# A change to a kernel

A Trainium2 kernel in raw Bass. Each change is traced through the code before it is run; then its result is given, and at the end why.

## The inputs

From the reference program:

~~~python
kernel_name = 'mk_sandwich_d1_jaxref_r8_cc53a6'
~~~

The reference program's inputs, by name, type and shape:

~~~text
L0_attn_x: float32 [1, 1024, 256]
L0_attn_w_norm: float32 [256]
L0_attn_W_in: float32 [1552, 256]
L0_attn_w_conv: float32 [512, 1, 4]
L0_attn_dt_bias: float32 [16]
L0_attn_A_log: float32 [16]
L0_attn_W_h2i: float32 [512, 16]
L0_attn_W_out: float32 [256, 512]
L0_ffn_gate_w: float32 [64, 256]
L0_ffn_e_bias: float32 [64]
L0_ffn_w1: float32 [64, 128, 256]
L0_ffn_w2: float32 [64, 256, 128]
L0_ffn_shared_up_w: float32 [512, 256]
L0_ffn_shared_down_w: float32 [256, 512]
~~~

## The kernel

This version passes the check below. Parts that the changes do not touch are left out, as marked.

~~~python
from contextlib import ExitStack
import numpy as np
import concourse.bass as bass
from concourse import mybir
P = 128
T, D = 1024, 256
NT = T // P
KD = D // P
DI, H, N, TAPS = 512, 16, 16, 4
CI = DI // P
HN = H * N
R = HN // P
HT = T // 2
HI = NT // 2
GT = 2
NGR = NT // GT
E, CAP, TOPK, NG, TOPG = 64, 64, 6, 8, 4
GE = E // NG
EI = 128
SHW = 512
SC = SHW // P
H2I = ((0, 1, 4, 5), (4, 5, 6, 7))
PAIRS = E // 2
RING = 8
LN_EPS, RMS_EPS, SCALE = 1e-5, 1.1920929e-07, 2.5
BIG = 1e30
ROW = D + E
WARM = 17
CHUNKS = [(h, c) for h in range(2) for c in range(CI)]
POOL_CONV = [(0, CI - 1), (1, CI - 1)]
HOTS = 4
F32 = mybir.dt.float32
F32R = mybir.dt.float32r
BF16 = mybir.dt.bfloat16
U32 = mybir.dt.uint32
ALU = mybir.AluOpType
ACT = mybir.ActivationFunctionType
AX_X = mybir.AxisListType.X
DT0, XI0, B0, C0, Z0 = 0, R, R + CI, 2 * R + CI, 3 * R + CI
NPROJ = Z0 + CI
WP = 2
NWP = NPROJ // WP
C_ID = 0
C_SEL = C_ID + P
C_TRI = C_SEL + P // 2
C_KEY = C_TRI + P
C_PAIR = C_KEY + NT
C_PAR = C_PAIR + PAIRS
C_SIDE = C_PAR + 2
NCONST = C_SIDE + 2
def constants():
    c = np.zeros((P, NCONST), np.float32)
    p = np.arange(P)
    c[:, C_ID:C_ID + P] = np.eye(P)
    c[:, C_SEL:C_SEL + P // 2] = (p[:, None] // (DI // H) == np.arange(P // 2)[None, :] // N) / (DI // H)
    c[:, C_TRI:C_TRI + P] = p[:, None] < p[None, :]
    c[:, C_KEY:C_KEY + NT] = T - (p[:, None] + P * np.arange(NT)[None, :])
    c[:, C_SIDE:C_SIDE + 2] = (p[:, None] // CAP) == np.arange(2)[None, :]
    e = p % E
    c[:, C_PAIR:C_PAIR + PAIRS] = (e[:, None] // 2) == np.arange(PAIRS)[None, :]
    c[:, C_PAR:C_PAR + 2] = (e[:, None] % 2) == np.arange(2)[None, :]
    return c
def program(nc, x, consts, w_in, chan, w_h2i, w_out, gate_w, e_bias, w_exp, w_su, w_sd, out):
    xf_dram = nc.dram_tensor("xf_rows", [T, ROW], F32, kind="Internal").ap()
# ... lines 65 to 67 left out
    with ExitStack() as ctx:
        def sb(name, shape, dt=F32):
            return ctx.enter_context(nc.sbuf_tensor(name, shape, dt))
        def sem(name):
            return ctx.enter_context(nc.semaphore(name))
        cst = sb("cst", [P, NCONST])
        ident = cst[:, C_ID:C_ID + P]
        ones_b = sb("ones_b", [P, P], BF16)
        tri_b = sb("tri_b", [P, P], BF16)
        with nc.sbuf_tensor("cv_sb", [P, CI, T], F32) as cv_sb:
            pass
        hot = sb("hot", [P, HOTS, T], F32R)
        x_sb = sb("x_sb", [P, NT, D])
        xl_sb = sb("xl_sb", [P, NT, D])
        xn_sb = sb("xn_sb", [P, NT, D])
        with nc.sbuf_tensor("xT_high", [P, KD, T], F32R) as xT_high:
            pass
        xT_sb = sb("xT_sb", [P, KD, T])
        xT_low = sb("xT_low", [P, KD, T], F32R)
        xi_sb = sb("xi_sb", [P, CI, TAPS - 1 + T])
        sz_sb = sb("sz_sb", [P, CI, T])
        b_sb = sb("b_sb", [P, R, T])
        c_sb = sb("c_sb", [P, R, T])
        sp_sb = sb("sp_sb", [P, R, T])
        dt_sb = sb("dt_sb", [P, R, T])
        da_sb = sb("da_sb", [P, R, T])
        w_high = sb("w_high", [P, KD, NPROJ * P], F32R)
        wh_sb = sb("wh_sb", [P, R, DI])
        wo_sb = sb("wo_sb", [P, CI, D])
        gw_sb = sb("gw_sb", [P, KD, E])
        eb_sb = sb("eb_sb", [P, E])
        su_sb = sb("su_sb", [P, KD, SHW])
        sd_sb = sb("sd_sb", [P, SC, D])
        ch_sb = sb("ch_sb", [P, CI * TAPS + KD + 2 * R])
        taps = ch_sb[:, 0:CI * TAPS].rearrange("p (c k) -> p c k", k=TAPS)
        w_norm = ch_sb[:, CI * TAPS:CI * TAPS + KD]
        dt_bias = ch_sb[:, CI * TAPS + KD:CI * TAPS + KD + R]
        a_log = ch_sb[:, CI * TAPS + KD + R:CI * TAPS + KD + 2 * R]
        neg_a = sb("neg_a", [P, R])
        with nc.sbuf_tensor("w_full", [P, KD, NPROJ * P], F32) as w_full:
            with nc.sbuf_tensor("w_low", [P, KD, NPROJ * P], F32R) as w_low:
                pass
        ring = sb("ring", [P, RING, 2, 2 * D])
        conv_part = sb("conv_part", [P, 2, HT])
        st = sb("st", [P, NT, 6])
        mv = sb("mv", [P, NT, 2])
        var = sb("var", [P, NT])
        rstd = sb("rstd", [P, NT])
        nmr = sb("nmr", [P, NT])
        msq = sb("msq", [P, NT])
        rms = sb("rms", [P, NT])
        both = sb("both", [P, NT])
        nmb = sb("nmb", [P, NT])
# ... lines 121 to 131 left out
        b_flat = b_sb[:, :, :].rearrange("p r t -> p (r t)")
        token_no = c_sb[:, 1, :]
        score = sp_flat[:, 0:512].rearrange("p (i e) -> p i e", e=E)
        biased = sp_flat[:, 512:1024].rearrange("p (i e) -> p i e", e=E)
        NE, NR = HI * E, NT * NG
# ... lines 137 to 141 left out
        picked = da_flat[:, 1024:1536].rearrange("p (i e) -> p i e", e=E)
        keyt = da_flat[:, 1536:2048].rearrange("p (i h e) -> p i h e", i=HI, h=2)
        masked = b_flat[:, 0:NT * (E + 2)].rearrange("p (i e) -> p i e", e=E + 2)
        masked2 = b_flat[:, 544:544 + NT * (E + 2)].rearrange("p (i e) -> p i e", e=E + 2)
        top8 = b_flat[:, 1100:1100 + 8 * NT].rearrange("p (i k) -> p i k", k=8)
        work = b_flat[:, 1300:1300 + HT]
        c_flat = c_sb[:, :, :].rearrange("p r t -> p (r t)")
        lists = c_flat[:, 0:CAP]
        ltab = c_flat[:, 64:192].rearrange("p (b c) -> p b c", b=2)
        tokf = c_flat[:, 192:192 + PAIRS]
        sel_b = sb("sel_b", [P, NT, E], BF16)
        wsum = sb("wsum", [P, NT])
        norm = sb("norm", [P, NT])
        tok_u = sb("tok_u", [P, PAIRS], U32)
        y_parts = sb("y_parts", [P, 2, 2, D], F32R)
        gate_s = sb("gate_s", [P, RING])
        gate2 = sb("gate2", [P, RING, 2])
        bank = [ctx.enter_context(nc.psum_tensor(f"bank{n}", [P, 512], F32)) for n in range(8)]
        total = [bank[4 + i // 2][:, D * (i % 2):D * (i % 2 + 1)] for i in range(NT)]
        def rows(buf):
            return [buf[:, i, :] for i in range(NT)]
        x_loaded = [sem(f"x_loaded{g}") for g in range(NGR)]
        cst_loaded = sem("cst_loaded")
        win_loaded = [sem(f"win_loaded{p}") for p in range(NWP)]
        w_high_ready = sem("w_high_ready")
        w_low_ready = sem("w_low_ready")
        ch_loaded = sem("ch_loaded")
        wh_loaded = sem("wh_loaded")
        wo_loaded = sem("wo_loaded")
        gw_loaded = sem("gw_loaded")
        eb_loaded = sem("eb_loaded")
# ... lines 173 to 183 left out
        xT_in_psum = sem("xT_in_psum")
        xT_high_ready = sem("xT_high_ready")
        xT_low_ready = sem("xT_low_ready")
        proj_done = sem("proj_done")
        dt_read = sem("dt_read")
        xi_ready = sem("xi_ready")
        conv_ready = sem("conv_ready")
        conv_pool_ready = sem("conv_pool_ready")
        pool_link = sem("pool_link")
        xs_ready = sem("xs_ready")
        abs_ready = sem("abs_ready")
        sp_ready = sem("sp_ready")
        dt_ready = sem("dt_ready")
        da_ready = sem("da_ready")
        b_ready = sem("b_ready")
        c_ready = sem("c_ready")
        z_ready = sem("z_ready")
        mean_done = sem("mean_done")
        mean_read = sem("mean_read")
        hc_ready = sem("hc_ready")
        h2i_done = sem("h2i_done")
        gated_ready = sem("gated_ready")
        mix_done = sem("mix_done")
        mix_read = sem("mix_read")
# ... lines 208 to 246 left out
        def load_slot(sp, s, j):
            sp.dma_start(ring[:, s, :, :].rearrange("p b n -> p (b n)"), w_exp[j, :, :]).then_inc(ring_loaded[s], 16)
        @block.sync
        def _(sp):
            w_v = w_in.rearrange("(k p) n -> p k n", p=P)
            for g in range(NGR):
# ... lines 253 to 256 left out
                for p in {1: (0, 1, 2), 3: range(3, NWP)}.get(g, ()):
                    cols = slice(WP * P * p, WP * P * (p + 1))
                    sp.dma_start(w_full[:, :, cols], w_v[:, :, cols]).then_inc(win_loaded[p], 16)
            sp.dma_start(wh_sb[:], w_h2i.rearrange("(r p) n -> p r n", p=P)).then_inc(wh_loaded, 16)
            sp.dma_start(wo_sb[:], w_out.rearrange("(c p) n -> p c n", p=P)).then_inc(wo_loaded, 16)
            sp.dma_start(gw_sb[:], gate_w.rearrange("(k p) n -> p k n", p=P)).then_inc(gw_loaded, 16)
            sp.dma_start(eb_sb[:], e_bias).then_inc(eb_loaded, 16)
# ... lines 264 to 268 left out
            for h in range(2):
                sp.wait_ge(xf_ready, HI * (h + 1))
                sp.dma_start(xf_v[:, HI * h:HI * (h + 1), 0:D], xn_sb[:, HI * h:HI * (h + 1), :]).then_inc(xf_stored, 16)
            sp.wait_ge(gates_ready, 1)
            sp.dma_start(xf_v[:, :, D:ROW], picked).then_inc(xf_stored, 16)
            with sp.Fori(0, PAIRS // RING - 1) as it:
                for q in range(RING):
                    sp.wait_ge(down_done, it * RING + (q + 1))
# ... lines 277 to 285 left out
            sp.wait_ge(out_stored, 16 * NGR)
        @block.gpsimd
        def _(pool):
            g = nc.gpsimd
            g.memset(xi_sb[:, :, 0:TAPS - 1], 0.0).then_inc(pads_zeroed, 1)
            g.memset(ones_b[:], 1.0).then_inc(consts_b, 1)
            pool.wait_ge(cst_loaded, 16)
            g.tensor_copy(tri_b[:], cst[:, C_TRI:C_TRI + P]).then_inc(consts_b, 1)
            for p in range(NWP):
                cols = slice(WP * P * p, WP * P * (p + 1))
                pool.wait_ge(win_loaded[p], 16)
                pool.wait_ge(w_high_ready, p + 1)
                g.tensor_tensor(out=w_low[:, :, cols], in0=w_full[:, :, cols], in1=w_high[:, :, cols].bitcast(F32),
                                op=ALU.subtract).then_inc(w_low_ready, 1)
            for i in range(NT):
                pool.wait_ge(nmr_ready, i // HI + 1)
                g.tensor_scalar(xl_sb[:, i, :], x_sb[:, i, :], rstd[:, i:i + 1], nmr[:, i:i + 1], ALU.mult, ALU.add)\
                    .then_inc(ln_ready, 1)
            steps = 0
            for h, c in POOL_CONV:
                pool.wait_ge(xi_ready, CI * h + c + 1)
                s = slice(HT * h, HT * (h + 1))
                def product(k, dst):
                    return g.tensor_scalar(dst, xi_sb[:, c, HT * h + k:HT * h + k + HT], taps[:, c, k:k + 1], None, ALU.mult)
                product(0, cv_sb[:, c, s])
                for k in range(1, TAPS):
                    product(k, conv_part[:, k % 2, :]).then_inc(pool_link, 1)
                    steps += 1
                    pool.wait_ge(pool_link, steps)
                    g.tensor_tensor(out=cv_sb[:, c, s], in0=cv_sb[:, c, s], in1=conv_part[:, k % 2, :], op=ALU.add)\
                        .then_inc(pool_link if k < TAPS - 1 else conv_pool_ready, 1)
                    steps += k < TAPS - 1
            for g in range(NGR):
                pool.wait_ge(ln_ready, NT + GT * (g + 1))
                gs = slice(GT * g, GT * (g + 1))
                nc.gpsimd.tensor_tensor(out=x_sb[:, gs, :], in0=x_sb[:, gs, :], in1=xl_sb[:, gs, :], op=ALU.add)\
                    .then_inc(x1_ready, 1)
            pool.wait_ge(h2i_done, 2 * CI)
            nc.gpsimd.iota(token_no, pattern=[[1, T]], base=0, channel_multiplier=0,
                           allow_small_or_imprecise_dtypes=True).then_inc(token_no_ready, 1)
            pool.wait_ge(tok_ready, 1)
            pool.wait_ge(xf_stored, 48)
            for j in range(PAIRS):
                if j >= RING:
                    pool.wait_ge(gT_done, j - RING + 1)
                    pool.wait_ge(gate_ready, j - RING + 1)
                pool.indirect_dma_start(out=xg[:, j % RING, :], out_offset=None, in_=xf_dram,
                                        in_offset=bass.IndirectOffsetOnAxis(ap=tok_u[:, j:j + 1], axis=0))\
                    .then_inc(gathered[j % RING], 16)
            for g in range(NGR - 1):
                pool.wait_ge(ln_ready, 2 * NT + GT * (g + 1))
                gs = slice(GT * g, GT * (g + 1))
                nc.gpsimd.tensor_tensor(out=x_sb[:, gs, :], in0=x_sb[:, gs, :], in1=xl_sb[:, gs, :], op=ALU.add)\
                    .then_inc(fin_ready, 1)
        @block.scalar
        def _(act):
            a = nc.scalar
            links = [0]
            def link(ins):
                links[0] += 1
                ins.then_inc(act_link, 1)
                act.wait_ge(act_link, links[0])
            roots = [0]
            a.preload_act_table(ACT.Sqrt)
            def root(src, s):
                roots[0] += 1
                act.wait_ge(var_ready, roots[0])
                a.activation(std[:, s], src[:, s], ACT.Sqrt).then_inc(std_ready, 1)
            def group(g):
                return slice(GT * g, GT * (g + 1))
            def half(h):
                return slice(HI * h, HI * (h + 1))
            def normalise(dst, src, g, n, ready):
                act.wait_ge(nmr_ready, n)
                for i in range(GT * g, GT * (g + 1)):
                    a.activation(dst[:, i, :], src[i], ACT.Identity, bias=nmr[:, i:i + 1],
                                 scale=rstd[:, i:i + 1]).then_inc(ready, 1)
            def x_high(h):
                for k in range(KD):
                    act.wait_ge(xT_in_psum, KD * h + k + 1)
                    a.activation(xT_high[:, k, HT * h:HT * (h + 1)], bank[KD * h + k][:], ACT.Copy,
                                 scale=w_norm[:, k:k + 1]).then_inc(xT_high_ready, 1)
            def weights_high(first, last):
                for p in range(first, last):
                    cols = slice(WP * P * p, WP * P * (p + 1))
                    act.wait_ge(win_loaded[p], 16)
                    a.activation(w_high[:, :, cols], w_full[:, :, cols], ACT.Copy).then_inc(w_high_ready, 1)
            root(var, half(0))
            weights_high(0, 1)
            root(msq, half(0))
            weights_high(1, 3)
            act.wait_ge(ch_loaded, 16)
            x_high(0)
            weights_high(3, NWP)
# ... lines 380 to 384 left out
            def dt_abs(h):
                s = slice(HT * h, HT * (h + 1))
                for r in range(R):
                    act.wait_ge(dt_read, R * h + r + 1)
                    a.activation(sp_sb[:, r, s], bank[4 + (NPROJ * h + DT0 + r) % 4][:], ACT.Abs,
                                 bias=dt_bias[:, r:r + 1]).then_inc(abs_ready, 1)
            def log_term(h):
                s = slice(HT * h, HT * (h + 1))
                for r in range(R):
                    act.wait_ge(abs_ready, R * h + r + 1)
                    link(a.activation(sp_sb[:, r, s], sp_sb[:, r, s], ACT.Exp, scale=-1.0))
                for r in range(R):
                    a.activation(sp_sb[:, r, s], sp_sb[:, r, s], ACT.Ln, bias=1.0).then_inc(sp_ready, 1)
            def decay(h):
                s = slice(HT * h, HT * (h + 1))
                for r in range(R):
                    act.wait_ge(dt_ready, R * h + r + 1)
                    a.activation(da_sb[:, r, s], dt_sb[:, r, s], ACT.Exp, scale=neg_a[:, r:r + 1]).then_inc(da_ready, 1)
            def leave(h, m, dst, ready, func=ACT.Copy):
                n = NPROJ * h + m
                act.wait_ge(proj_done, n + 1)
                a.activation(dst, bank[4 + n % 4][:], func).then_inc(ready, 1)
            for h in range(2):
                s = slice(HT * h, HT * (h + 1))
                if h:
                    a.preload_act_table_set("natural_log_exp_and_others")
                dt_abs(h)
                if h:
                    log_term(h)
                for c in range(CI):
                    leave(h, XI0 + c, xi_sb[:, c, TAPS - 1 + HT * h:TAPS - 1 + HT * (h + 1)], xi_ready)
                if h == 0:
                    log_term(h)
                for r in range(R):
                    leave(h, B0 + r, b_sb[:, r, s], b_ready)
                if h == 0:
                    x_high(1)
                for r in range(R):
                    leave(h, C0 + r, c_sb[:, r, s], c_ready)
                decay(h)
                for r in range(R):
                    for c in (2 * r, 2 * r + 1):
                        if (h, c) in POOL_CONV:
                            act.wait_ge(conv_pool_ready, POOL_CONV.index((h, c)) + 1)
                        else:
                            act.wait_ge(conv_ready, sum((h, c) not in POOL_CONV for h, c in CHUNKS[:CI * h + c + 1]))
                        a.activation(cv_sb[:, c, s], cv_sb[:, c, s], ACT.Silu).then_inc(xs_ready, 1)
                    for c in (2 * r, 2 * r + 1):
                        leave(h, Z0 + c, sz_sb[:, c, s], z_ready, ACT.Silu)
            def shared_hidden(first, last):
                for n in range(first, last):
                    m, h = n % SC, n // SC
                    act.wait_ge(up_s_done, n + 1)
                    dst = hs_sb[:, m, HT * h:HT * (h + 1)]
                    a.activation(dst, bank[4 + n % 4][:], ACT.Relu).then_inc(up_s_read, 1)
                    act.wait_ge(up_s_read, n + 1)
                    a.activation(dst, dst, ACT.Square).then_inc(hs_ready, 1)
            def leave_transposed(h, first):
                for k in range(KD):
                    act.wait_ge(xfT_in_psum, KD * h + k + 1)
                    a.activation(xT_sb[:, k, HT * h:HT * (h + 1)], bank[first + k][:], ACT.Copy).then_inc(xfT_ready, 1)
            def score_half(h, b):
                act.wait_ge(logits_done, h + 1)
                a.activation(score[:, HI * h:HI * (h + 1), :], bank[b][:, 0:HI * E].rearrange("p (i e) -> p i e", e=E),
                             ACT.Sigmoid).then_inc(score_ready, 1)
            for h in range(2):
                ga, gb = 2 * h, 2 * h + 1
                n = 2 + 2 * ga
                root(var, group(ga))
                normalise(xl_sb, rows(xn_sb), ga, n + 1, ln_ready)
                root(var, group(gb))
                root(var, group(ga))
                normalise(xl_sb, rows(xn_sb), gb, n + 2, ln_ready)
                normalise(xn_sb, rows(x_sb), ga, n + 3, xf_ready)
                root(var, group(gb))
                normalise(xn_sb, rows(x_sb), gb, n + 4, xf_ready)
                if h == 0:
                    leave_transposed(0, 4)
            a.preload_act_table(ACT.Sigmoid)
            score_half(0, 3)
            leave_transposed(1, 0)
            shared_hidden(0, 1)
            score_half(1, 2)
            shared_hidden(1, 2 * SC)
            def hidden_out(q, j):
                act.wait_ge(hT_done, j + 1)
                a.activation(hT[:, q % 2, :], bank[3][:, 0:P], ACT.Copy).then_inc(hT_ready, 1)
            def y_high(q, j):
                act.wait_ge(down_done, j + 1)
                act.wait_ge(gate_ready, j + 1)
                if not (type(j) is int and j < 2):
                    act.wait_ge(added, j - 1)
                a.activation(y_parts[:, q % 2, 0, :], bank[1][:, 0:D], ACT.Copy, scale=gate_s[:, q:q + 1])\
                    .then_inc(y_high_ready, 1)
            def expert_steps(it):
                for q in range(RING):
                    act.wait_ge(gT_done, it * RING + (q + 1))
                    a.activation(xgT[:, q % 2, :], bank[0][:, 0:D], ACT.Copy).then_inc(gT_ready, 1)
                    if q > 1 or type(it) is not int:
                        hidden_out((q - 2) % RING, it * RING + (q - 2))
                    if q > 2 or type(it) is not int:
                        y_high((q - 3) % RING, it * RING + (q - 3))
                    act.wait_ge(up_done, it * RING + (q + 1))
                    a.activation(hr[:, q % 2, :], bank[2][:, 0:EI], ACT.Relu).then_inc(relu_ready, 1)
            expert_steps(0)
            with act.Fori(1, PAIRS // RING) as it:
                expert_steps(it)
            for n in range(PAIRS, PAIRS + 3):
# ... lines 493 to 502 left out
        def _(dve):
            v = nc.vector
            links = [0]
            def link(ins):
                links[0] += 1
                ins.then_inc(dve_link, 1)
                dve.wait_ge(dve_link, links[0])
            def stats(buf, g):
                tiles = range(GT * g, GT * (g + 1))
                for i in tiles:
                    ins = v.bn_stats(st[:, i, :], buf[i])
                link(ins)
                for i in tiles:
                    ins = v.bn_aggr(mv[:, i, :], st[:, i, :])
                link(ins)
                s = slice(GT * g, GT * (g + 1))
                v.tensor_scalar(var[:, s], mv[:, s, 1], LN_EPS, None, ALU.add).then_inc(var_ready, 1)
            roots = [0]
            def shift(g):
                s = slice(GT * g, GT * (g + 1))
                roots[0] += 1
                dve.wait_ge(std_ready, roots[0])
                link(v.reciprocal(rstd[:, s], std[:, s]))
                v.scalar_tensor_tensor(out=nmr[:, s], in0=mv[:, s, 0], scalar=-1.0, in1=rstd[:, s],
                                       op0=ALU.mult, op1=ALU.mult).then_inc(nmr_ready, 1)
            def step_size(h):
                s = slice(HT * h, HT * (h + 1))
                for r in range(R):
                    n = NPROJ * h + DT0 + r
                    dve.wait_ge(proj_done, n + 1)
                    v.tensor_scalar(dt_sb[:, r, s], bank[4 + n % 4][:], dt_bias[:, r:r + 1], 0.0, ALU.add, ALU.max)\
                        .then_inc(dt_read, 1)
# ... lines 535 to 564 left out
            def x_low(h):
                for k in range(KD):
                    dve.wait_ge(xT_high_ready, KD * h + k + 1)
                    t = slice(HT * h, HT * (h + 1))
                    v.scalar_tensor_tensor(out=xT_low[:, k, t], in0=bank[KD * h + k][:], scalar=w_norm[:, k:k + 1],
                                           in1=xT_high[:, k, t].bitcast(F32), op0=ALU.mult, op1=ALU.subtract)\
                        .then_inc(xT_low_ready, 1)
            norm_half(0)
            dve.wait_ge(ch_loaded, 16)
            x_low(0)
            norm_half(1)
            def convolve(h, c):
                s = slice(HT * h, HT * (h + 1))
                dve.wait_ge(xi_ready, CI * h + c + 1)
                link(v.tensor_scalar(cv_sb[:, c, s], xi_sb[:, c, HT * h:HT * h + HT], taps[:, c, 0:1], None, ALU.mult))
                for k in range(1, TAPS):
                    ins = v.scalar_tensor_tensor(out=cv_sb[:, c, s], in0=xi_sb[:, c, HT * h + k:HT * h + k + HT],
                                                 scalar=taps[:, c, k:k + 1], in1=cv_sb[:, c, s],
                                                 op0=ALU.mult, op1=ALU.add)
                    if k < TAPS - 1:
                        link(ins)
                    else:
                        ins.then_inc(conv_ready, 1)
            def scan(h, r):
                s = slice(HT * h, HT * (h + 1))
                dve.wait_ge(dt_ready, R * h + r + 1)
                dve.wait_ge(da_ready, R * h + r + 1)
                dve.wait_ge(mean_done, R * h + r + 1)
                v.tensor_tensor(dt_sb[:, r, s], bank[R * h + r][:], dt_sb[:, r, s], ALU.mult).then_inc(mean_read, 1)
                dve.wait_ge(mean_read, R * h + r + 1)
                dve.wait_ge(b_ready, R * h + r + 1)
                link(v.tensor_tensor(b_sb[:, r, s], dt_sb[:, r, s], b_sb[:, r, s], ALU.mult))
                first = 0.0 if h == 0 else sp_sb[:, r, HT - 1:HT]
                link(v.tensor_tensor_scan(sp_sb[:, r, s], da_sb[:, r, s], b_sb[:, r, s], first, ALU.mult, ALU.add))
                dve.wait_ge(c_ready, R * h + r + 1)
                v.tensor_tensor(c_sb[:, r, s], sp_sb[:, r, s], c_sb[:, r, s], ALU.mult).then_inc(hc_ready, 1)
            def finish_dt(h):
                s = slice(HT * h, HT * (h + 1))
                for r in range(R):
                    dve.wait_ge(sp_ready, R * h + r + 1)
                    dve.wait_ge(dt_read, R * h + r + 1)
                    v.tensor_tensor(dt_sb[:, r, s], dt_sb[:, r, s], sp_sb[:, r, s], ALU.add).then_inc(dt_ready, 1)
            dve.wait_ge(pads_zeroed, 1)
            convolve(0, 0)
            convolve(0, 1)
            finish_dt(0)
            x_low(1)
            convolve(0, 2)
            step_size(1)
            scan(0, 0)
            convolve(1, 0)
            finish_dt(1)
            scan(0, 1)
            for c in range(1, CI - 1):
                convolve(1, c)
            def gate(h, first, last):
                s = slice(HT * h, HT * (h + 1))
                for c in range(first, last):
                    dve.wait_ge(h2i_done, CI * h + c + 1)
                    dve.wait_ge(z_ready, CI * h + c + 1)
                    v.tensor_tensor(cv_sb[:, c, s], bank[H2I[h][c]][:], sz_sb[:, c, s], ALU.mult).then_inc(gated_ready, 1)
            def mixed(g):
                for i in range(GT * g, GT * (g + 1)):
                    dve.wait_ge(mix_done, i + 1)
                    v.tensor_tensor(xn_sb[:, i, :], bank[i % HI][:, 0:D], xl_sb[:, i, :], ALU.add)\
                        .then_inc(mix_read, 1)
                dve.wait_ge(mix_read, GT * (g + 1))
                stats(rows(xn_sb), g)
            def x1_stats(g):
                dve.wait_ge(x1_ready, g + 1)
                stats(rows(x_sb), g)
            def layer_norms(h):
                ga, gb = 2 * h, 2 * h + 1
                mixed(ga)
                shift(ga)
                mixed(gb)
                x1_stats(ga)
                shift(gb)
                shift(ga)
                if h == 0:
                    gate(1, 0, 2)
                x1_stats(gb)
                shift(gb)
            def flat(ap):
                return ap.rearrange("p i e -> p (i e)")
            def merge(first, low_first, last, low_last, hi, tmp, lo, sec):
                v.tensor_tensor(hi, first, last, ALU.max)
                v.tensor_tensor(tmp, first, last, ALU.min)
                link(v.tensor_tensor(lo, low_first, low_last, ALU.max))
                link(v.tensor_tensor(sec, tmp, lo, ALU.max))
            def score_groups(h):
                s = slice(HI * h, HI * (h + 1))
                dve.wait_ge(score_ready, h + 1)
                link(v.tensor_tensor(biased[:, s, :], score[:, s, :], eb_sb[:].unsqueeze(1).to_broadcast([P, HI, E]),
                                     ALU.add))
                grp = flat(biased[:, s, :]).rearrange("p (g m) -> p g m", m=GE)
                v.tensor_tensor(t4[0], grp[:, :, 0:4], grp[:, :, 4:8], ALU.max)
                link(v.tensor_tensor(t4[1], grp[:, :, 0:4], grp[:, :, 4:8], ALU.min))
                merge(t4[0][:, :, 0:2], t4[1][:, :, 0:2], t4[0][:, :, 2:4], t4[1][:, :, 2:4],
                      t2[0], t2[1], t2[2], t2[3])
                merge(t2[0][:, :, 0], t2[3][:, :, 0], t2[0][:, :, 1], t2[3][:, :, 1], g1[0], g1[1], g1[2], g1[3])
                link(v.tensor_tensor(flat(gs[:, s, :]), g1[0], g1[3], ALU.add))
# ... lines 667 to 687 left out
                link(ins)
                v.tensor_tensor(sel_b[:], masked[:, :, 0:E], masked2[:, :, 0:E], ALU.not_equal)\
                    .then_inc(sel_ready, 1)
                dve.wait_ge(sel_ready, 1)
                link(v.tensor_tensor(picked, score, sel_b[:], ALU.mult))
                link(v.tensor_reduce(wsum[:], picked, AX_X, ALU.add))
            gate(0, 0, 2)
            scan(1, 0)
            gate(0, 2, CI)
            scan(1, 1)
            dve.wait_ge(ln_ready, NT)
            layer_norms(0)
            gate(1, 2, CI)
            layer_norms(1)
            dve.wait_ge(eb_loaded, 16)
            score_groups(0)
            score_groups(1)
            route()
            link(v.tensor_scalar(wsum[:], wsum[:], 1e-20, None, ALU.add))
            link(v.reciprocal(norm[:], wsum[:]))
# ... lines 708 to 710 left out
            keep_h = biased.rearrange("p (h i) e -> p i h e", h=2)
            key_h = cst[:, C_KEY:C_KEY + NT].rearrange("p (h i) -> p i h", h=2).unsqueeze(3).to_broadcast([P, HI, 2, E])
            v.tensor_tensor(keyt, keep_h, key_h, ALU.mult).then_inc(keyt_ready, 1)
            v.scalar_tensor_tensor(out=picked, in0=picked, scalar=SCALE,
# ... lines 715 to 731 left out
            def y_low(q, j):
                dve.wait_ge(y_high_ready, j + 1)
                v.scalar_tensor_tensor(out=y_parts[:, q % 2, 1, :], in0=bank[1][:, 0:D], scalar=gate_s[:, q:q + 1],
                                       in1=y_parts[:, q % 2, 0, :].bitcast(F32), op0=ALU.mult, op1=ALU.subtract)\
                    .then_inc(y_low_ready, 1)
            def expert_steps(it):
# ... lines 738 to 765 left out
            last = slice(GT * (NGR - 1), NT)
            v.tensor_tensor(x_sb[:, last, :], x_sb[:, last, :], xl_sb[:, last, :], ALU.add).then_inc(fin_last, 1)
        @block.tensor
        def _(pe):
# ... lines 770 to 775 left out
            def transpose_x(h):
                pe.wait_ge(xn_ready, HI * (h + 1))
                for k in range(KD):
                    for i in range(HI):
                        ins = t.transpose(bank[KD * h + k][:, P * i:P * (i + 1)],
                                          xn_sb[:, HI * h + i, P * k:P * (k + 1)], ident)
                    ins.then_inc(xT_in_psum, 1)
            def wait_left(n):
                h, m = divmod(n, NPROJ)
                for first, count, left in ((Z0, CI, z_ready), (C0, R, c_ready), (B0, R, b_ready),
                                           (XI0, CI, xi_ready), (DT0, R, abs_ready)):
                    if m >= first:
                        pe.wait_ge(left, count * h + m - first + 1)
                        return
            def project(h, first, last):
                for m in range(first, last):
                    n = NPROJ * h + m
# ... lines 793 to 802 left out
            def mean(h, r):
                for q in range(2):
                    c = 2 * r + q
                    pe.wait_ge(xs_ready, CI * h + c + 1)
                    ins = t.matmul(bank[R * h + r][P // 2 * q:P // 2 * (q + 1), :], cst[:, C_SEL:C_SEL + P // 2],
                                   cv_sb[:, c, HT * h:HT * (h + 1)], start=True, stop=True)
                ins.then_inc(mean_done, 1)
# ... lines 810 to 818 left out
            project(1, XI0, NPROJ)
            def transpose_group(g, first):
                pe.wait_ge(xf_ready, GT * (g + 1))
                for k in range(KD):
                    for i in range(GT * g, GT * (g + 1)):
                        ins = t.transpose(bank[first + k][:, P * (i % HI):P * (i % HI + 1)],
                                          xn_sb[:, i, P * k:P * (k + 1)], ident)
                    if g % 2:
                        ins.then_inc(xfT_in_psum, 1)
            def score_experts(h, b):
                pe.wait_ge(xfT_ready, KD * (h + 1))
                for i in range(HI * h, HI * (h + 1)):
                    for k in range(KD):
                        ins = t.matmul(bank[b][:, E * (i % HI):E * (i % HI + 1)], xT_sb[:, k, P * i:P * (i + 1)],
                                       gw_sb[:, k, :], start=(k == 0), stop=(k == KD - 1))
                ins.then_inc(logits_done, 1)
            def shared_up(first, last):
                for n in range(first, last):
                    m, h = n % SC, n // SC
                    if n >= 4:
                        pe.wait_ge(up_s_read, n - 3)
                    for k in range(KD):
                        ins = t.matmul(bank[4 + n % 4][:], su_sb[:, k, P * m:P * (m + 1)],
                                       xT_sb[:, k, HT * h:HT * (h + 1)], start=(k == 0), stop=(k == KD - 1))
                    ins.then_inc(up_s_done, 1)
            def shared_down(first, last):
                for i in range(first, last):
                    pe.wait_ge(hs_ready, SC * (i // HI + 1))
                    for m in range(SC):
                        t.matmul(total[i], hs_sb[:, m, P * i:P * (i + 1)], sd_sb[:, m, :],
                                 start=(m == 0 and i % 2 == 0), stop=False)
            def spread(h, first, last):
                pe.wait_ge(hc_ready, R * (h + 1))
                for c in range(first, last):
                    b = H2I[h][c]
                    if h and b in H2I[0]:
                        pe.wait_ge(gated_ready, H2I[0].index(b) + 1)
                    elif b >= 4:
                        wait_left(2 * NPROJ - CI + b - 4)
                    for r in range(R):
                        ins = t.matmul(bank[b][:], wh_sb[:, r, P * c:P * (c + 1)],
                                       c_sb[:, r, HT * h:HT * (h + 1)], start=(r == 0), stop=(r == R - 1))
                    ins.then_inc(h2i_done, 1)
            def mix(h):
                pe.wait_ge(gated_ready, CI * (h + 1))
                for i in range(HI * h, HI * (h + 1)):
                    if h:
                        pe.wait_ge(mix_read, i - HI + 1)
                    elif i >= R:
                        pe.wait_ge(mean_read, i + 1)
                    for c in range(CI):
                        ins = t.matmul(bank[i % HI][:, 0:D], cv_sb[:, c, P * i:P * (i + 1)], wo_sb[:, c, :],
                                       start=(c == 0), stop=(c == CI - 1))
                    ins.then_inc(mix_done, 1)
            pe.wait_ge(wh_loaded, 16)
            spread(0, 0, 2)
            mean(1, 0)
            mean(1, 1)
            spread(0, 2, CI)
            pe.wait_ge(wo_loaded, 16)
            mix(0)
            spread(1, 0, CI)
            pe.wait_ge(gated_ready, 2 * CI)
            transpose_group(0, 4)
            transpose_group(1, 4)
            mix(1)
            pe.wait_ge(gw_loaded, 16)
            pe.wait_ge(mix_read, NT)
            score_experts(0, 3)
# ... lines 888 to 898 left out
            pe.wait_ge(sel_ready, 1)
            t.matmul(bank[1][:], tri_b[:], sel_b[:].rearrange("p i e -> p (i e)"), start=True, stop=False)
            for i in range(NT - 1):
                rest = NT - 1 - i
                ins = t.matmul(bank[1][:, E * (i + 1):E * NT].rearrange("p (i e) -> p i e", e=E), ones_b[:],
                         sel_b[:, i, :].unsqueeze(1).to_broadcast([P, rest, E]), start=False, stop=(rest == 1))
            ins.then_inc(pos_done, 1)
            pe.wait_ge(keyt_ready, 1)
            for i in range(HI):
                ins = t.transpose(bank[3][:, P * i:P * (i + 1)], keyt[:, i, :, :].rearrange("p h e -> p (h e)"), ident)
            ins.then_inc(keys_in_psum, 1)
# ... lines 910 to 914 left out
            def transpose_slots(it, q):
                pe.wait_ge(gathered[q], it * 16 + 16)
                if not (type(it) is int and it * RING + q < 1):
                    pe.wait_ge(gT_ready, it * RING + q)
                for k in range(KD):
                    ins = t.transpose(bank[0][:, P * k:P * (k + 1)], xg[:, q, P * k:P * (k + 1)], ident)
                ins.then_inc(gT_done, 1)
            def up(it, q):
                s = q % 2
                pe.wait_ge(ring_loaded[q], it * 16 + 16)
                pe.wait_ge(gT_ready, it * RING + (q + 1))
                if not (type(it) is int and it * RING + q < 1):
                    pe.wait_ge(hid_ready, it * RING + q)
                for k in range(KD):
                    for b in range(2):
                        ins = t.matmul(bank[2][CAP * b:CAP * (b + 1), 0:EI],
                                       xgT[:, s, P * k + CAP * b:P * k + CAP * (b + 1)],
                                       ring[:, q, b, P * k:P * (k + 1)], start=(k == 0), stop=(k == KD - 1))
                ins.then_inc(up_done, 1)
            def turn(q, j):
                pe.wait_ge(hid_ready, j + 1)
                if not (type(j) is int and j < 1):
                    pe.wait_ge(hT_ready, j)
                t.transpose(bank[3][:, 0:P], hx[:, q % 2, :], ident).then_inc(hT_done, 1)
            def down(q, j):
                s = q % 2
                pe.wait_ge(hT_ready, j + 1)
                if not (type(j) is int and j < 1):
                    pe.wait_ge(y_low_ready, j)
                for b in range(2):
                    ins = t.matmul(bank[1][CAP * b:CAP * (b + 1), 0:D], hT[:, s, CAP * b:CAP * (b + 1)],
                                   ring[:, q, b, D:2 * D], start=True, stop=True)
                ins.then_inc(down_done, 1)
            def add(q, j):
                pe.wait_ge(hot_ready, j + 1)
                pe.wait_ge(y_low_ready, j + 1)
                for i in range(NT):
                    for part in range(2):
                        ins = t.matmul(total[i], hot[:, q % HOTS, P * i:P * (i + 1)], y_parts[:, q % 2, part, :],
                                       start=False, stop=False)
                ins.then_inc(added, 1)
            def add_last():
                pe.wait_ge(hot_ready, PAIRS)
                pe.wait_ge(y_low_ready, PAIRS)
                for i in range(NT):
                    for q in (RING - 2, RING - 1):
                        for part in range(2):
                            end = i % 2 == 1 and q == RING - 1 and part == 1
                            ins = t.matmul(total[i], hot[:, q % HOTS, P * i:P * (i + 1)], y_parts[:, q % 2, part, :],
                                           start=False, stop=end)
                    if i % 2:
                        ins.then_inc(sum_done, 1)
            def expert_steps(it, last=False):
                for q in range(RING):
                    if q + 1 < RING:
                        transpose_slots(it, q + 1)
                    elif not last:
                        transpose_slots(it + 1, 0)
                    up(it, q)
                    for lag, step in ((1, turn), (2, down), (3, add)):
                        if q >= lag or type(it) is not int or it:
                            step((q - lag) % RING, it * RING + (q - lag))
# ... lines 977 to 986 left out
def kernel(L0_attn_x, L0_attn_w_norm, L0_attn_W_in, L0_attn_w_conv, L0_attn_dt_bias, L0_attn_A_log, L0_attn_W_h2i,
# ... lines 988 to 991 left out
    W = np.asarray(L0_attn_W_in)
# ... lines 993 to 995 left out
    def by_partition(a):
        return np.asarray(a).reshape(-1, P).T
# ... lines 998 to 1004 left out
    arrays = {
# ... lines 1006 to 1012 left out
        "e_bias": np.tile(np.asarray(L0_ffn_e_bias)[None, :], (P, 1)),
# ... lines 1014 to 1019 left out
    aps = [nc.dram_tensor(f"in_{n}", a.shape, mybir.dt.from_np(a.dtype), kind="ExternalInput").ap()
           for n, a in arrays.items()]
    out = nc.dram_tensor("out_x", (1, T, D), F32, kind="ExternalOutput").ap()
# ... lines 1023 to 1026 left out
~~~

## The check

Each version is built for the chip and then run in the instruction-level simulator with its race detector on. The run must end, and the outputs must be finite and agree with the reference within bounds. A version can fail by a data race, a semaphore race, a deadlock, NaN or inf, wrong values, a read of memory that it has not written, or a refusal by the build. The simulator fills memory that was never written with NaN and refuses most reads of bytes that still belong to an earlier tile.

## Change 1, to the kernel above

~~~diff
--- before.py
+++ after.py
@@ -27,7 +27,7 @@
 ROW = D + E
 WARM = 17
 CHUNKS = [(h, c) for h in range(2) for c in range(CI)]
-POOL_CONV = [(0, CI - 1), (1, CI - 1)]
+POOL_CONV = [(1, CI - 1)]
 HOTS = 4
 F32 = mybir.dt.float32
 F32R = mybir.dt.float32r
@@ -76,6 +76,8 @@
         tri_b = sb("tri_b", [P, P], BF16)
         with nc.sbuf_tensor("cv_sb", [P, CI, T], F32) as cv_sb:
             pass
+        with nc.sbuf_tensor("cv_low", [P, CI, T], F32R) as cv_low:
+            pass
         hot = sb("hot", [P, HOTS, T], F32R)
         x_sb = sb("x_sb", [P, NT, D])
         xl_sb = sb("xl_sb", [P, NT, D])
@@ -84,6 +86,8 @@
             pass
         xT_sb = sb("xT_sb", [P, KD, T])
         xT_low = sb("xT_low", [P, KD, T], F32R)
+        with nc.sbuf_tensor("cv_high", [P, CI, TAPS - 1 + T], F32R) as cv_high:
+            pass
         xi_sb = sb("xi_sb", [P, CI, TAPS - 1 + T])
         sz_sb = sb("sz_sb", [P, CI, T])
         b_sb = sb("b_sb", [P, R, T])
@@ -92,8 +96,14 @@
         dt_sb = sb("dt_sb", [P, R, T])
         da_sb = sb("da_sb", [P, R, T])
         w_high = sb("w_high", [P, KD, NPROJ * P], F32R)
-        wh_sb = sb("wh_sb", [P, R, DI])
-        wo_sb = sb("wo_sb", [P, CI, D])
+        with nc.sbuf_tensor("wh_sb", [P, R, DI], F32) as wh_sb:
+            pass
+        wh_low = sb("wh_low", [P, R, DI], F32R)
+        with nc.sbuf_tensor("wo_sb", [P, CI, D], F32) as wo_sb:
+            pass
+        wo_low = sb("wo_low", [P, CI, D], F32R)
+        wh_high = sb("wh_high", [P, R, DI], F32R)
+        wo_high = sb("wo_high", [P, CI, D], F32R)
         gw_sb = sb("gw_sb", [P, KD, E])
         eb_sb = sb("eb_sb", [P, E])
         su_sb = sb("su_sb", [P, KD, SHW])
@@ -108,7 +118,6 @@
             with nc.sbuf_tensor("w_low", [P, KD, NPROJ * P], F32R) as w_low:
                 pass
         ring = sb("ring", [P, RING, 2, 2 * D])
-        conv_part = sb("conv_part", [P, 2, HT])
         st = sb("st", [P, NT, 6])
         mv = sb("mv", [P, NT, 2])
         var = sb("var", [P, NT])
@@ -153,6 +162,8 @@
         wsum = sb("wsum", [P, NT])
         norm = sb("norm", [P, NT])
         tok_u = sb("tok_u", [P, PAIRS], U32)
+        with nc.sbuf_tensor("conv_part", [P, 2, HT], F32) as conv_part:
+            pass
         y_parts = sb("y_parts", [P, 2, 2, D], F32R)
         gate_s = sb("gate_s", [P, RING])
         gate2 = sb("gate2", [P, RING, 2])
@@ -190,6 +201,12 @@
         conv_ready = sem("conv_ready")
         conv_pool_ready = sem("conv_pool_ready")
         pool_link = sem("pool_link")
+        mixw_high_ready = sem("mixw_high_ready")
+        mixw_ready = sem("mixw_ready")
+        c_high_ready = sem("c_high_ready")
+        c_low_ready = sem("c_low_ready")
+        cv_high_ready = sem("cv_high_ready")
+        cv_low_ready = sem("cv_low_ready")
         xs_ready = sem("xs_ready")
         abs_ready = sem("abs_ready")
         sp_ready = sem("sp_ready")
@@ -301,6 +318,13 @@
                 pool.wait_ge(nmr_ready, i // HI + 1)
                 g.tensor_scalar(xl_sb[:, i, :], x_sb[:, i, :], rstd[:, i:i + 1], nmr[:, i:i + 1], ALU.mult, ALU.add)\
                     .then_inc(ln_ready, 1)
+            for n, (full, high, low, loaded) in enumerate(((wh_sb, wh_high, wh_low, wh_loaded),
+                                                           (wo_sb, wo_high, wo_low, wo_loaded))):
+                pool.wait_ge(loaded, 16)
+                g.tensor_copy(high[:], full[:]).then_inc(mixw_high_ready, 1)
+                pool.wait_ge(mixw_high_ready, n + 1)
+                g.tensor_tensor(out=low[:], in0=full[:], in1=high[:].bitcast(F32), op=ALU.subtract)\
+                    .then_inc(mixw_ready, 1)
             steps = 0
             for h, c in POOL_CONV:
                 pool.wait_ge(xi_ready, CI * h + c + 1)
@@ -315,7 +339,18 @@
                     g.tensor_tensor(out=cv_sb[:, c, s], in0=cv_sb[:, c, s], in1=conv_part[:, k % 2, :], op=ALU.add)\
                         .then_inc(pool_link if k < TAPS - 1 else conv_pool_ready, 1)
                     steps += k < TAPS - 1
+            def mixed_low(h, first, last):
+                s = slice(HT * h, HT * (h + 1))
+                for c in range(first, last):
+                    pool.wait_ge(cv_high_ready, CI * h + c + 1)
+                    nc.gpsimd.tensor_tensor(out=cv_low[:, c, s], in0=cv_sb[:, c, s],
+                                            in1=cv_high[:, c, s].bitcast(F32), op=ALU.subtract).then_inc(cv_low_ready, 1)
+            mixed_low(0, 0, CI)
             for g in range(NGR):
+                if g == 1:
+                    mixed_low(1, 0, 2)
+                elif g == 2:
+                    mixed_low(1, 2, CI)
                 pool.wait_ge(ln_ready, NT + GT * (g + 1))
                 gs = slice(GT * g, GT * (g + 1))
                 nc.gpsimd.tensor_tensor(out=x_sb[:, gs, :], in0=x_sb[:, gs, :], in1=xl_sb[:, gs, :], op=ALU.add)\
@@ -404,6 +439,15 @@
                 n = NPROJ * h + m
                 act.wait_ge(proj_done, n + 1)
                 a.activation(dst, bank[4 + n % 4][:], func).then_inc(ready, 1)
+            def c_high_part(h, r):
+                s = slice(HT * h, HT * (h + 1))
+                act.wait_ge(hc_ready, R * h + r + 1)
+                a.activation(xT_high[:, r, s], c_sb[:, r, s], ACT.Copy).then_inc(c_high_ready, 1)
+            def cv_high_part(h, first, last):
+                s = slice(HT * h, HT * (h + 1))
+                for c in range(first, last):
+                    act.wait_ge(gated_ready, CI * h + c + 1)
+                    a.activation(cv_high[:, c, s], cv_sb[:, c, s], ACT.Copy).then_inc(cv_high_ready, 1)
             for h in range(2):
                 s = slice(HT * h, HT * (h + 1))
                 if h:
@@ -422,6 +466,9 @@
                 for r in range(R):
                     leave(h, C0 + r, c_sb[:, r, s], c_ready)
                 decay(h)
+                if h:
+                    c_high_part(0, 0)
+                    c_high_part(0, 1)
                 for r in range(R):
                     for c in (2 * r, 2 * r + 1):
                         if (h, c) in POOL_CONV:
@@ -431,6 +478,10 @@
                         a.activation(cv_sb[:, c, s], cv_sb[:, c, s], ACT.Silu).then_inc(xs_ready, 1)
                     for c in (2 * r, 2 * r + 1):
                         leave(h, Z0 + c, sz_sb[:, c, s], z_ready, ACT.Silu)
+            cv_high_part(0, 0, 2)
+            c_high_part(1, 0)
+            cv_high_part(0, 2, CI)
+            c_high_part(1, 1)
             def shared_hidden(first, last):
                 for n in range(first, last):
                     m, h = n % SC, n // SC
@@ -456,9 +507,12 @@
                 root(var, group(ga))
                 normalise(xl_sb, rows(xn_sb), gb, n + 2, ln_ready)
                 normalise(xn_sb, rows(x_sb), ga, n + 3, xf_ready)
+                if h == 0:
+                    cv_high_part(1, 0, 2)
                 root(var, group(gb))
                 normalise(xn_sb, rows(x_sb), gb, n + 4, xf_ready)
                 if h == 0:
+                    cv_high_part(1, 2, CI)
                     leave_transposed(0, 4)
             a.preload_act_table(ACT.Sigmoid)
             score_half(0, 3)
@@ -598,6 +652,11 @@
                 link(v.tensor_tensor_scan(sp_sb[:, r, s], da_sb[:, r, s], b_sb[:, r, s], first, ALU.mult, ALU.add))
                 dve.wait_ge(c_ready, R * h + r + 1)
                 v.tensor_tensor(c_sb[:, r, s], sp_sb[:, r, s], c_sb[:, r, s], ALU.mult).then_inc(hc_ready, 1)
+            def c_low_part(h, r):
+                s = slice(HT * h, HT * (h + 1))
+                dve.wait_ge(c_high_ready, R * h + r + 1)
+                v.tensor_tensor(xT_low[:, r, s], c_sb[:, r, s], xT_high[:, r, s].bitcast(F32), ALU.subtract)\
+                    .then_inc(c_low_ready, 1)
             def finish_dt(h):
                 s = slice(HT * h, HT * (h + 1))
                 for r in range(R):
@@ -610,13 +669,16 @@
             finish_dt(0)
             x_low(1)
             convolve(0, 2)
+            convolve(0, 3)
             step_size(1)
             scan(0, 0)
             convolve(1, 0)
             finish_dt(1)
             scan(0, 1)
-            for c in range(1, CI - 1):
-                convolve(1, c)
+            convolve(1, 1)
+            c_low_part(0, 0)
+            c_low_part(0, 1)
+            convolve(1, 2)
             def gate(h, first, last):
                 s = slice(HT * h, HT * (h + 1))
                 for c in range(first, last):
@@ -694,7 +756,9 @@
             gate(0, 0, 2)
             scan(1, 0)
             gate(0, 2, CI)
+            c_low_part(1, 0)
             scan(1, 1)
+            c_low_part(1, 1)
             dve.wait_ge(ln_ready, NT)
             layer_norms(0)
             gate(1, 2, CI)
@@ -848,7 +912,7 @@
                         t.matmul(total[i], hs_sb[:, m, P * i:P * (i + 1)], sd_sb[:, m, :],
                                  start=(m == 0 and i % 2 == 0), stop=False)
             def spread(h, first, last):
-                pe.wait_ge(hc_ready, R * (h + 1))
+                pe.wait_ge(c_low_ready, R * (h + 1))
                 for c in range(first, last):
                     b = H2I[h][c]
                     if h and b in H2I[0]:
@@ -856,26 +920,33 @@
                     elif b >= 4:
                         wait_left(2 * NPROJ - CI + b - 4)
                     for r in range(R):
-                        ins = t.matmul(bank[b][:], wh_sb[:, r, P * c:P * (c + 1)],
-                                       c_sb[:, r, HT * h:HT * (h + 1)], start=(r == 0), stop=(r == R - 1))
+                        cc, tt = slice(P * c, P * (c + 1)), slice(HT * h, HT * (h + 1))
+                        t.matmul(bank[b][:], wh_high[:, r, cc], xT_high[:, r, tt], start=(r == 0), stop=False)
+                        t.matmul(bank[b][:], wh_high[:, r, cc], xT_low[:, r, tt], start=False, stop=False)
+                        ins = t.matmul(bank[b][:], wh_low[:, r, cc], xT_high[:, r, tt],
+                                       start=False, stop=(r == R - 1))
                     ins.then_inc(h2i_done, 1)
             def mix(h):
-                pe.wait_ge(gated_ready, CI * (h + 1))
+                pe.wait_ge(cv_low_ready, CI * (h + 1))
                 for i in range(HI * h, HI * (h + 1)):
                     if h:
                         pe.wait_ge(mix_read, i - HI + 1)
                     elif i >= R:
                         pe.wait_ge(mean_read, i + 1)
                     for c in range(CI):
-                        ins = t.matmul(bank[i % HI][:, 0:D], cv_sb[:, c, P * i:P * (i + 1)], wo_sb[:, c, :],
-                                       start=(c == 0), stop=(c == CI - 1))
+                        o, tt = bank[i % HI][:, 0:D], slice(P * i, P * (i + 1))
+                        t.matmul(o, cv_high[:, c, tt], wo_high[:, c, :], start=(c == 0), stop=False)
+                        t.matmul(o, cv_high[:, c, tt], wo_low[:, c, :],
+                                 start=False, stop=False)
+                        ins = t.matmul(o, cv_low[:, c, tt], wo_high[:, c, :],
+                                       start=False, stop=(c == CI - 1))
                     ins.then_inc(mix_done, 1)
-            pe.wait_ge(wh_loaded, 16)
+            pe.wait_ge(mixw_ready, 1)
             spread(0, 0, 2)
             mean(1, 0)
             mean(1, 1)
             spread(0, 2, CI)
-            pe.wait_ge(wo_loaded, 16)
+            pe.wait_ge(mixw_ready, 2)
             mix(0)
             spread(1, 0, CI)
             pe.wait_ge(gated_ready, 2 * CI)
~~~

### Trace

1. Hunks in order:
- `POOL_CONV` shrinks to `[(1, CI - 1)]`; chunk (0,3) leaves Pool.
- `cv_low` overlays `cv_sb` and `hot`; `cv_high` (row 1027 elements) overlays `xi_sb`.
- `wh_low` and `wo_low` overlay `wh_sb` and `wo_sb`; `wh_high` and `wo_high` are new.
- `conv_part` becomes an overlay under `y_parts`.
- Six semaphores are added.
- Pool gains the weight split and `mixed_low`.
- ACT gains `c_high_part` (into `xT_high`) and `cv_high_part`.
- DVE gains `c_low_part` (into `xT_low`) and `convolve(0, 3)`.
- `spread` and `mix` become three F32R products, with new waits.

2. Space. Growth is 4096 + 4096 for `wh_high` and `wo_high`, minus 4096 for the separate `conv_part`, so +4096. The printed allocations after the change, in bytes per partition:
- constants and bf16 tables 1968; `hot` 16384; x, xl, xn 24576; `xT_sb` and `xT_low` 16384; `xi_sb` 16432; `sz_sb` 16384; five R buffers 40960; `w_high` 14336. Subtotal 147424.
- wh/wo low and high 16384; `gw_sb` and `eb_sb` 768; su/sd 8192; `ch_sb` and `neg_a` 96; `ring` 32768; statistics 480. Subtotal 206112.
- `sel_b` 1024; `wsum`, `norm`, `tok_u` 192; `y_parts` 4096; gates 96. Sum 211520.

The Trainium skill's SBUF page gives about 208 KiB usable. That leaves about 1,300 bytes for padding and the omitted allocations of lines 121 to 131. A separate `xg` of 10240 bytes would not have fitted even before, so the large omitted names are not all separate buffers. A small `std` fits. The total cannot be closed exactly; a residual risk stays.

3. Conv counts. DVE increments `conv_ready` in the order (0,0) to (0,3), then (1,0), (1,1), (1,2). ACT waits for 1..4, then 5, 6, 7, from `sum((h, c) not in POOL_CONV ...)`. For (1,3) it waits `conv_pool_ready` 1, index 0 plus 1. Can `convolve(0, 3)` stall DVE? It needs `xi_ready` 4, made in ACT's h = 0 pass before any `conv_ready` wait. `x_low(1)` before it needs `x_high(1)`, also earlier in that pass. Closed.

4. Weight split. Pool waits `loaded`, copies F32 to F32R, waits `mixw_high_ready` n+1, then subtracts in place: `low[:]` has the bytes of `full[:]`, same shape and order, so each element is read and replaced at one address. PE waits `mixw_ready` 1 before `spread` and 2 before `mix(0)`. Both operands are in SBUF, legal for Pool. The name `g` is still `nc.gpsimd` here; it is rebound only by the later `for g in range(NGR)`, and `mixed_low` says `nc.gpsimd`. Good.

5. `xT_high` reuse. Does `c_high_part(0, r)` overwrite columns 0:512 that `project(0)` still reads? ACT has run `leave(1, C0 + r, ...)`, waiting `proj_done` up to 14+9+1 = 24, above 14; the Trainium skill says matmuls complete in program order. `project` is partly left out, but `xT_high` is produced by halves. `x_low(0)` on DVE finished before the `scan` that gives `hc_ready`. For half 1, ACT has passed all Z leaves, so `proj_done` is 28. `c_low_part` waits `c_high_ready`, inheriting these orders before it overwrites `xT_low`. Later, `leave_transposed` writes `xT_sb` over `xT_high` only after `xfT_in_psum`, incremented on PE after `spread(1, 0, CI)`. Closed.

6. First cycle candidate: ACT at h = 1 waits `hc_ready` 2 while DVE waits `c_high_ready`. DVE order is `scan(0, 0)`, `convolve(1, 0)`, `finish_dt(1)`, `scan(0, 1)`, `convolve(1, 1)`, `c_low_part(0, 0)`. ACT's preceding `decay(1)` needs `dt_ready` 4 from `finish_dt(1)`, already issued. `finish_dt(1)` needs `sp_ready` 4 from `log_term(1)`, earlier on ACT. `scan(0, 1)` needs `mean_done` 2, whose `mean(0, 1)` call is in the omitted PE lines; its inputs `xs_ready` 3 and 4 come from ACT's first pass. `convolve(1, 2)` then follows, and ACT's Silu of (1,2) comes after `c_high_part(0, 1)`. No cycle.

7. Second half start. `spread(0, 0, 2)` needs `c_low_ready` 2, available. `gate(0, 0, 2)` gives `gated_ready` 2, `cv_high_part(0, 0, 2)` runs, then `c_high_part(1, 0)` needs `hc_ready` 3 from `scan(1, 0)`, next on DVE. `gate(0, 2, CI)` feeds the next ACT call; `c_low_part(1, 0)` needs only `c_high_part(1, 0)`. Then `scan(1, 1)`, `c_high_part(1, 1)` and `c_low_part(1, 1)` make 4, which `spread(1, ...)` awaits. Closed.

8. Pool cycle in the layer norms. `mixed_low(0, 0, CI)` reaches `cv_low_ready` 4 and frees `mix(0)`. For g = 0, `ln_ready` 10 yields `x1_ready` 1. At g = 1, `mixed_low(1, 0, 2)` waits `cv_high_ready` 6. ACT gives it after `normalise(xn_sb, rows(x_sb), ga, n + 3, xf_ready)`, with `gated_ready` 6 from `gate(1, 0, 2)`, which DVE runs before `x1_stats(gb)`. So `x1_ready` 2 is not needed by its own producer. At g = 2, counts 7 and 8 come from `gate(1, 2, CI)` after `layer_norms(0)`, which needs only `x1_ready` 2. ACT's `cv_high_part(1, 2, CI)` precedes `leave_transposed(0, 4)`, and PE issues both transpose groups before `mix(1)`. No loop.

9. `cv_high` over `xi_sb`. Half 0 writes row columns 0..511. `convolve(0, c)` read 0..514 and is finished, since `gated_ready` follows it. `convolve(1, c)` reads from 512 to 1026, disjoint. Half 1 writes 512..1023 after `gated_ready` 5..8; each follows mean(1), hence Silu and `conv_ready` or `conv_pool_ready`. Row pitch 1027 matches in both views; a 4-byte start suits the dtype. Closed.

10. `cv_low` over `cv_sb`: the subtraction waits `cv_high_ready`, so ACT's read is done, and mean's read precedes the gate. PE's wait on `cv_low_ready` carries the gate's reads of banks 0 and 1; banks 2 and 3 keep `mean_read` 3 and 4. `conv_part` is dead before `y_parts`, because ACT waited `conv_pool_ready`. `iota` over `c_sb` waits `h2i_done` 8, after all c reads.

11. PSUM flags: `spread` starts only at the first product of r = 0, and `mix` only at c = 0. Each has high×high, high×low and low×high; the dropped term is low×low. F32R pairs with F32R throughout. `mixw_high_ready`, `mixw_ready` and `cv_low_ready` are incremented only by Pool, so no wait on them is met by another producer.

12. No fault was found in the printed code. The riskiest new access is `cv_high_part` writing over `xi_sb`; it closes at `act.wait_ge(gated_ready, CI * h + c + 1)`. Residual risks are the about 1,300 bytes left and the omitted lines. A pass is expected.

Verdict before the run: it passes the check (chance of passing: 82 in 100).

### Result

The version passed the check.

## Why change 1 passed

A near version deadlocked:

~~~text
DeadlockException: Deadlock detected!
simulate(): machine quiescent with 32 timeline(s) still parked — deadlock:
  core 0 I-1008: parked on SemWait { wait: SyncWait { sync_type: semaphore, id: 142, ant_name: Some("xi_ready"), wait_mode: sem_ge_imm, wait_value: Some(5), wait_reg: None }, receive_overhead_ns: 7 }
  core 0 I-1838: parked on SemWait { wait: SyncWait { sync_type: semaphore, id: 152, ant_name: Some("xs_ready"), wait_mode: sem_ge_imm, wait_value: Some(4), wait_reg: None }, receive_overhead_ns: 29 }
[cut]
~~~

From that version to this one:

~~~diff
--- before.py
+++ after.py
@@ -670,4 +670,5 @@
             x_low(1)
             convolve(0, 2)
+            convolve(0, 3)
             step_size(1)
             scan(0, 0)
~~~

The change empties Pool of chunk (0,3): `POOL_CONV = [(1, CI - 1)]`. ACT then takes the else branch for it and waits `conv_ready` at 4, the count of non-Pool chunks up to (0,3). DVE must therefore make four increments before it needs anything from ACT's h = 1 pass. `convolve(0, 0)`, `convolve(0, 1)` and `convolve(0, 2)` make three; the added `convolve(0, 3)` makes the fourth, ahead of `step_size(1)`, `scan(0, 0)` and `convolve(1, 0)`. It needs only `xi_ready` 4, which ACT gives before its first Silu wait.

The near version lacks that call. `conv_ready` stops at 3, and the next increment would come from `convolve(1, 0)`, which waits `xi_ready` 5. ACT issues that only in its h = 1 pass, behind its wait for 4. This is a cycle. I-1008, parked on `xi_ready` 5, is likely DVE in `convolve(1, 0)`; I-1838, on `xs_ready` 4, is likely PE in `mean(0, 1)`. ACT's own parked wait is in the cut part.

The deciding rule, from the code, is that the engine ACT waits on must produce each chunk before waiting on a later result of ACT. In the kernel before the change, Pool produced chunk (0,3) through `conv_pool_ready`.

On a chip. No chip run of this version is shown, and a pass in the simulator leaves that open.

The trace in hindsight. The forecast was right. Step 3 decided it: it lists `conv_ready` increments (0,0) to (0,3) before (1,0), matches them to ACT's waits 1 to 4, and shows that `convolve(0, 3)` needs only `xi_ready` 4. It did not ask what the missing call would do. Step 6 covered the neighbouring waits.



The recounts hold: 211520 bytes with about 1,300 left, waits 5, 6 and 7 for half 1, and `proj_done` 24 and 28. Step 2 left space open, and the pass settles that it builds. Steps 5 and 6 rested partly on left-out lines, `project` and the `mean(0, 1)` call.

To carry over. When a work item is taken off one engine's list, check that another engine now produces it and raises the semaphore its consumer counts, at a place in that engine's order before any wait that depends on the consumer going on.
